# A change to a kernel

A Trainium2 kernel in raw Bass. Each change is traced through the code before it is run; then its result is given, and at the end why.

## The inputs

The reference program's inputs, by name, type and shape:

~~~text
L0_attn_x: float32 [16, 256, 128]
L0_attn_Wq: float32 [128, 128]
L0_attn_Wk: float32 [128, 128]
L0_attn_Wv: float32 [128, 128]
L0_attn_Wo: float32 [128, 128]
L0_ffn_Wr: float32 [8, 128]
L0_ffn_A: float32 [8, 64, 128]
L0_ffn_Bw: float32 [8, 128, 64]
L1_attn_Wq: float32 [128, 128]
L1_attn_Wk: float32 [128, 128]
L1_attn_Wv: float32 [128, 256]
L1_attn_Wg: float32 [128, 256]
L1_attn_Wo: float32 [256, 128]
L1_attn_gn_weight: float32 [64]
L1_ffn_Wqkv: float32 [6, 128, 3072]
L1_ffn_q_scale: float32 [6, 64]
L1_ffn_k_scale: float32 [6, 64]
L1_ffn_Wo: float32 [6, 1024, 128]
L1_ffn_ln_g: float32 [6, 128]
L1_ffn_ln_b: float32 [6, 128]
L1_ffn_W1: float32 [6, 128, 682]
L1_ffn_b1: float32 [6, 682]
L1_ffn_W2: float32 [6, 341, 128]
L1_ffn_b2: float32 [6, 128]
~~~

## The kernel

This version passes the check below. Parts that the changes do not touch are left out, as marked.

~~~python
from contextlib import ExitStack
import numpy as np
import concourse.bass as bass
from concourse import mybir
F32 = mybir.dt.float32
BF16 = mybir.dt.bfloat16
ALU = mybir.AluOpType
ACT = mybir.ActivationFunctionType
AX = mybir.AxisListType.X
P = 128
B, T, D = 16, 256, 128
PAD = 40
TILES = T // P
NEG = -1e30
EPS = 1e-5
# ... lines 16 to 21 stand in the diff
E, R = 8, 64
EC = E * R // P
RH, RK, RV = 4, 32, 64
DEPTH, WH, WD, WIN = 6, 16, 64, 32
INNER = WH * WD
HALF = 8
STEPS = TILES * (WH // HALF)
NPAIR = HALF // 2
NWIN = P // WIN
# ... lines 31 to 37 stand in the diff
r_xcopy r_qk0 r_qk1 r_v r_g r_taken0 r_taken1 r_rotated r_vtaken r_gtaken r_scored r_decayed r_summed r_squared
r_ssq r_logged r_inv r_evicted r_ratio r_gated r_wo r_added r_cleared
w_shifted0 w_shifted1 w_fused w_fused_taken0 w_fused_taken1 w_qk w_q_squared w_k_squared w_k_rotated w_q_rotated w_sums w_guarded
# ... lines 41 to 45 left out
def passed(count):
    return count + 1
# ... lines 48 to 52 left out
def program(nc, h, out):
    def sb(name, shape):
        return nc.alloc_sbuf_tensor(name, shape, F32)
    sems = {}
    def sem(name):
        if name not in sems:
            sems[name] = nc.alloc_semaphore(name)
        return sems[name]
# ... lines 61 to 66 stand in the diff
    banks = nc.alloc_psum_tensor("banks", [P, 8, 512], F32)
    a_w = sb("a_w", [P, 4, P])
    a_hm = sb("a_hm", [P, 4])
    a_mask = sb("a_mask", [P, P])
    e_wr = sb("e_wr", [P, E])
# ... lines 72 to 74 left out
    e_before = sb("e_before", [B, E, E])
# ... lines 76 to 83 left out
    w_v = sb("w_v", [P, WH // 2, P])
    w_o = sb("w_o", [P, WH // 2, P])
    w_base = sb("w_base", [P, 2 * TILES, 2 * WD])
    w_scl = sb("w_scl", [P, 2 * WD])
    w_tab = sb("w_tab", [P, 2 * TILES, 2 * WD])
# ... lines 89 to 92 left out
    def load_all(sp):
        loaded = sem("loaded")
        n_loads = [0]
        def load(dst, src):
            sp.dma_start(dst, src).then_inc(loaded, 16)
            n_loads[0] += 1
        for dst, name in ((ident, "ident"), (a_w, "a_w"), (a_hm, "a_hm"), (a_mask, "a_mask"),
                          (e_wr, "e_wr"), (e_a, "e_a"), (e_b, "e_b"), (e_spread, "e_spread"),
                          (r_w, "r_w"), (r_wv, "r_wv"), (r_wg, "r_wg"), (r_wo, "r_wo"),
                          (r_tab, "r_tab"), (r_gn, "r_gn"), (r_decay, "r_decay"), (w_base, "w_base"),
                          (w_mask, "w_mask")):
            load(dst[:], h[name])
        load(e_before[:], h["e_before"].partition_broadcast(B))
        load_window_weights(sp, sem("w_weights"), h, 0, w_qk, w_v, w_o, w_scl)
        sp.wait_ge(loaded, 16 * n_loads[0])
    def count(eng, part):
        for name in COUNTED[part::4]:
            eng.sem_inc(sem(name), 1)
# ... lines 111 to 116 stand in the diff
        @block.tensor
        def _(pe):
            count(pe, 0)
# ... lines 120 to 126 left out
        @block.vector
        def _(dve):
            nc.vector.memset(mean_w[:], 1.0 / D)
# ... lines 130 to 158 stand in the diff
            def _(sp):
# ... lines 160 to 203 stand in the diff
    WIDE = 40
    xa = [sb(f"a_x{i}", [P, T]) for i in range(2)]
    kT = [sb(f"a_kT{i}", [P, T]) for i in range(2)]
# ... lines 207 to 216 left out
    S = {n: sem("a_" + n) for n in (
        "cleared xcopy proj qmasked vproj vtaken scored masked copied maxed centred0 centred1 exped turned "
        "taken valued logged inverse odone wo_done added").split()}
# ... lines 220 to 236 left out
    with nc.Block() as block:
        @block.gpsimd
        def _(pool):
            def copy(b, k):
                pool.wait_ge(S["vproj"], passed(b - 1))
                pool.sem_inc(sem("gate"), 1)
                nc.gpsimd.tensor_copy(xa[k][:], norm[:, bass.ds(b * T, T)]).then_inc(S["xcopy"], 1)
            for b in range(2):
                nc.gpsimd.tensor_copy(xa[b][:], norm[:, b * T:(b + 1) * T]).then_inc(S["xcopy"], 1)
# ... lines 246 to 261 left out
        def _(pe):
# ... lines 263 to 275 left out
            def iteration(j, k, b, n, live, more):
                j2, j3 = (j - 2) % ROUNDS, (j - 3) % ROUNDS
                k3 = k if j == 3 else 1 - k
                def turn(part):
# ... lines 280 to 288 left out
                if live(0):
                    if j == 0:
                        pe.wait_ge(S["qmasked"], passed(b + 1))
                    if live(1):
                        pe.wait_ge(S["copied"], passed(n(1)))
# ... lines 294 to 346 left out
        def _(dve):
# ... lines 348 to 355 left out
            def iteration(j, k, b, n, live, more):
                if j == 2 and live(10):
                    add(b - 2, k)
                if live(1):
# ... lines 360 to 364 left out
                    dve.wait_ge(S["copied"], passed(n(1)))
# ... lines 366 to 379 left out
                if live(4) and j == 3:
                    dve.wait_ge(S["inverse"], passed(b))
                    if live(8):
                        dve.wait_ge(S["wo_done"], passed(b - 1))
                    nc.vector.tensor_tensor(oT[:], banks[:, 7 - k, 0:T], rtotal[:], ALU.mult).then_inc(S["odone"], 1)
# ... lines 385 to 388 left out
        def _(act):
            nc.scalar.preload_act_table_set("natural_log_exp_and_others")
            def take_queries_keys(b, k):
                act.wait_ge(S["proj"], passed(b + 1))
                nc.scalar.activation(kT[k][:], banks[:, 7 - k, T:2 * T], ACT.Copy)
                for r in range(ROUNDS):
                    last = nc.scalar.activation(qm[k][:, r, :], banks[:, 7 - k, 0:T], ACT.Copy,
                                                scale=head_mask[:, r:r + 1])
# ... lines 397 to 403 left out
            def invert(b, k):
                act.wait_ge(S["valued"], passed(b * ROUNDS))
                nc.scalar.activation(rtotal[:], banks[:, 6 + k, T:2 * T], ACT.Ln).then_inc(S["logged"], 1)
                act.wait_ge(S["logged"], passed(b))
                nc.scalar.activation(rtotal[:], rtotal[:], ACT.Exp, scale=-1.0).then_inc(S["inverse"], 1)
            def iteration(j, k, b, n, live, more):
                j1, j2 = (j - 1) % ROUNDS, (j - 2) % ROUNDS
                def take(part):
                    act.wait_ge(S["turned"], passed(n(2) * 3 - 2 + part))
                    nc.scalar.activation(prT[j2 % 2][:].rearrange("p s a q -> p (s a q)")[:, part * 512:(part + 1) * 512],
                                         banks[:, 4 + part % 2, :], ACT.Copy).then_inc(S["taken"], 1)
# ... lines 415 to 423 left out
                if live(0):
                    act.wait_ge(S["masked"], passed(n(0)))
                    nc.scalar.activation(sc[j % 2][:, :, P:2 * P], banks[:, 0:4, P:2 * P], ACT.Copy)\
                        .then_inc(S["copied"], 1)
                if live(1):
                    act.wait_ge(S["centred0"], passed(n(1) * 2))
                    act.wait_ge(S["centred1"], passed(n(1)))
                    nc.scalar.activation(columns(pr[j1 % 2]), columns(sc[j1 % 2]), ACT.Exp, scale=A_SCALE)\
# ... lines 432 to 437 left out
                    take_values(b + 1, 1 - k)
            act.wait_ge(S["cleared"], passed(5))
            take_queries_keys(0, 0)
# ... lines 441 to 451 stand in the diff
    lg = sb("e_lg", [B, E])
    top = sb("e_top", [B, 1])
    ahead = sb("e_ahead", [B, E, E])
# ... lines 455 to 458 left out
    G = {n: sem("e_" + n) for n in (
        "first_mean first_centred first_squared first_var first_logged first_inverse first_scaled logits "
        "copied topped compared tied untied led counted ranked lowered exped kept summed inverted gates").split()}
    def chunk(buf, c):
        return buf[:, c * CH:(c + 1) * CH]
    def of(buf):
# ... lines 465 to 484 stand in the diff
                        .then_inc(G["first_var"], 1)
                if c >= BEHIND:
                    variance(c - BEHIND)
                if c == 3:
                    pe.wait_ge(G["first_scaled"], 1)
                    nc.tensor.matmul(banks[0:B, side, 2 * B:2 * B + E], first[:], wr[:], start=True, stop=True)\
                        .then_inc(G["logits"], 1)
            for c in range(NCH - BEHIND, NCH):
# ... lines 493 to 517 stand in the diff
            dve.wait_ge(G["copied"], 1)
# ... lines 519 to 538 stand in the diff
            dve.wait_ge(G["ranked"], 1)
            dve.wait_ge(G["exped"], 1)
            nc.vector.tensor_tensor(ex[:], ex[:], rank[:], ALU.mult).then_inc(G["kept"], 1)
            scale(4)
            dve.wait_ge(G["kept"], 1)
            nc.vector.tensor_reduce(tot[:], ex[:], AX, ALU.add).then_inc(G["summed"], 1)
            scale(5)
            dve.wait_ge(G["summed"], 1)
            nc.vector.reciprocal(tot[:], tot[:]).then_inc(G["inverted"], 1)
            scale(6)
            dve.wait_ge(G["inverted"], 1)
            nc.vector.tensor_scalar(gates[:], ex[:], tot[:], None, ALU.mult).then_inc(G["gates"], 1)
# ... lines 551 to 561 stand in the diff
                .then_inc(G["first_logged"], 1)
# ... lines 563 to 575 stand in the diff
    gcol = sb("e_gcol", [P, EC, B])
    bg = [sb(f"e_bg{i}", [P, EC, P]) for i in range(2)]
    wb = [sb(f"e_wb{i}", [P, P]) for i in range(2)]
# ... lines 579 to 590 left out
    with nc.Block() as block:
        @block.tensor
        def _(pe):
# ... lines 594 to 608 left out
            nc.tensor.transpose(banks[0:E, 5, 0:B], gates[:], ident[0:B, 0:B]).then_inc(turned, 1)
# ... lines 610 to 616 left out
        def _(dve):
            def scale(b, k):
                nc.vector.tensor_tensor(bg[k][:], eb[:], gcol[:, :, bass.ds(b, 1)].broadcast_to([P, EC, P]),
                                        ALU.mult).then_inc(gated, 1)
# ... lines 621 to 642 left out
def retention(nc, sem, sb, xT, norm, banks, eps_col, w, wv, wg, wo, gn, tab, decay):
# ... lines 644 to 652 left out
    inverse = sb("r_inverse", [P, 2, T])
# ... lines 654 to 656 left out
    S = {n: sem("r_" + n) for n in (
        "xcopy qk0 qk1 v g taken0 taken1 rotated vtaken gtaken scored decayed summed squared ssq logged inv evicted ratio "
        "gated wo added cleared").split()}
# ... lines 660 to 670 left out
    with nc.Block() as block:
        @block.gpsimd
        def _(pool):
            def iteration(i, k, live):
                if live(0):
                    pool.wait_ge(S["g"], passed(i))
                    pool.sem_inc(sem("gate"), 1)
                    nc.gpsimd.tensor_copy(xa[:], norm[:, bass.ds(i * T, T)]).then_inc(S["xcopy"], 1)
                if live(2):
# ... lines 680 to 682 left out
                    nc.gpsimd.tensor_tensor(ratio[:], g[k][:], inverse[:], ALU.mult).then_inc(S["ratio"], 1)
# ... lines 684 to 689 left out
        def _(pe):
            def iteration(i, k, live):
                if live(0):
# ... lines 693 to 703 left out
                    if live(2):
                        pe.wait_ge(S["logged"], passed(i - 1))
# ... lines 706 to 752 left out
                if live(2):
# ... lines 754 to 761 left out
                    last.then_inc(S["wo"], 1)
                if live(1):
                    pe.wait_ge(S["squared"], passed(i))
                    if live(0):
                        pe.wait_ge(S["vtaken"], passed(i + 1))
                    else:
                        pe.wait_ge(S["logged"], passed(i - 1))
# ... lines 769 to 773 left out
        def _(dve):
# ... lines 775 to 778 left out
            nc.vector.tensor_scalar(wo[:], wo[:], gn[:], None, ALU.mult).then_inc(S["cleared"], 1)
            def iteration(i, k, live):
                if live(0):
# ... lines 782 to 784 left out
                    nc.vector.tensor_tensor(rot[:], flat(QA), tab[:, 0, :, :], ALU.mult).then_inc(S["taken0"], 1)
# ... lines 786 to 788 left out
                    nc.vector.tensor_tensor(rot2[:], flat(QB), tab[:, 1, :, :], ALU.mult).then_inc(S["taken1"], 1)
                if live(2):
                    dve.wait_ge(S["ratio"], passed(i - 1))
                    dve.wait_ge(S["evicted"], passed(i - 1))
                    dve.wait_ge(S["wo"], passed(i - 2))
                    nc.vector.tensor_tensor(oT[:], o[k][:], ratio[:], ALU.mult).then_inc(S["gated"], 1)
# ... lines 795 to 805 left out
                if live(2):
                    dve.wait_ge(S["wo"], passed(i - 1))
# ... lines 808 to 811 left out
        def _(act):
            def iteration(i, k, live):
                if live(2):
                    act.wait_ge(S["ssq"], passed(i - 1))
                    nc.scalar.activation(logs[:], banks[:, VB, :], ACT.Ln, bias=eps_col[:]).then_inc(S["logged"], 1)
                    act.wait_ge(S["logged"], passed(i - 1))
# ... lines 818 to 833 left out
                if live(1):
# ... lines 835 to 837 left out
                    nc.scalar.activation(squares[:], o[1 - k][:].rearrange("p a t -> p (a t)"), ACT.Square).then_inc(S["squared"], 1)
            pipeline(act, iteration)
@scoped
def layers(nc, sem, sb, h, xT, spare0, spare1, banks, ident, wqk, wv, wo, wvo, base, scl, tab, mask, w1, w2, col,
# ... lines 842 to 871 left out
    inverse = sb("m_inverse_std", [P, PER * TILES])
    power = sb("m_power", [P, PER * TILES])
    nm = [slot(spare1, MG + 3 + k) for k in range(2)]
    S = {n: sem("w_" + n) for n in (
        "weights mlp_weights shifted0 shifted1 fused fused_taken0 fused_taken1 qk q_squared k_squared k_rotated q_rotated sums "
        "guarded logged rnorm added normed turned q_turned k_turned u_made u_taken edged scored masked maxed centred "
        "exped totalled total_logged inverse weighted p_turned p_taken valued y_taken y_turned residual ready tabled").split()}
# ... lines 879 to 913 left out
    with nc.Block() as block:
# ... lines 915 to 936 left out
        def _(pool):
# ... lines 938 to 943 left out
            def one_layer(layer):
# ... lines 945 to 955 left out
                def invert(c):
                    pool.wait_ge(M["varied"], passed(layer * NCH + c + 1))
                    pool.sem_inc(sem("gate"), 1)
                    nc.gpsimd.tensor_tensor(inverse[:], spread[:], power[:], ALU.pow).then_inc(M["inverse"], 1)
# ... lines 960 to 999 left out
        def _(pe):
# ... lines 1001 to 1030 left out
            def one_layer(layer):
# ... lines 1032 to 1083 left out
                def iteration(j, seq, n, live, final):
# ... lines 1085 to 1091 left out
                    def turn(i):
# ... lines 1093 to 1099 left out
                    def values(a):
                        pe.wait_ge(S["u_taken"], passed((n(0) - 1) * 2 + a))
                        pe.sem_inc(sem("gate"), 1)
                        for w in (2 * a, 2 * a + 1):
                            lo = (w - 2 * a) * 2 * P
                            for g in range(NPAIR):
                                first = hh * HALF + 2 * g
# ... lines 1107 to 1111 left out
                    def turn_probabilities():
# ... lines 1113 to 1116 left out
                        for i in range(4):
                            chunk = probabilities(pr[j3 % 2], i % 2).rearrange("p (a n) -> p a n", n=P)[:, i // 2]
                            last = nc.tensor.transpose(banks[:, 3, i * P:(i + 1) * P], chunk, ident[:])
                        last.then_inc(S["p_turned"], 1)
                    def apply_probabilities():
# ... lines 1122 to 1131 left out
                        for i in range(4):
                            par, half = i // 2, i % 2
                            for w in range(NWIN):
# ... lines 1135 to 1142 left out
                                chunk = 2 * par + (1 - half)
# ... lines 1144 to 1216 left out
                def chunk(c, k):
                    turn_stream(c + 1, 1 - k)
                    up(c, k, 0)
                    up(c, k, 1)
                    down(c - 1, 1 - k, (0,))
                    up(c, k, 2)
                    turn_back(c + 1)
                    down(c - 1, 1 - k, (1, 2))
# ... lines 1225 to 1248 left out
        def _(dve):
# ... lines 1250 to 1256 left out
            def first(layer):
                for i, squared, rotated in ((1, "k_squared", "k_rotated"), (0, "q_squared", "q_rotated")):
                    dve.wait_ge(S[squared], passed(layer * N + 1))
# ... lines 1260 to 1268 left out
            def one_layer(layer):
# ... lines 1270 to 1284 left out
                def apply(c, early=False):
                    dve.wait_ge(M["inverse"], passed(done + c + 1))
# ... lines 1287 to 1307 left out
                def iteration(j, seq, n, live, final):
                    t, j2 = j // 2, (j - 2) % STEPS
                    tail = not live(0)
                    def rotate(i, name):
                        src = banks[:, i, :].rearrange("p (h d) -> p h d", d=WD)
                        for cs, dst in ((0, t1), (1, t2)):
                            nc.vector.tensor_tensor(
                                dst[j % 2][:, i * C:(i + 1) * C].rearrange("p (h d) -> p h d", d=WD), src,
                                tab[:, 2 * t + cs, i * WD:(i + 1) * WD].unsqueeze(1).broadcast_to([P, HALF, WD]),
                                ALU.mult).then_inc(S[name], 1)
                    if live(2):
# ... lines 1319 to 1329 left out
                        for par in range(2):
                            nc.vector.tensor_tensor(
                                pr[j2 % 2][:, :, par * NPAIR:(par + 1) * NPAIR].rearrange("p a g r -> p g a r"),
                                heads[:, par], mx[j2 % 2][:, par * NPAIR:(par + 1) * NPAIR].unsqueeze(2).unsqueeze(3)
                                .broadcast_to([P, NPAIR, 2, WIN]), ALU.subtract).then_inc(S["centred"], 1)
# ... lines 1335 to 1369 left out
                def chunk(c, k):
                    measure(c + 1)
                    hidden(c, k, 0)
                    apply(c + 1)
                    hidden(c, k, 1)
                    hidden(c, k, 2)
                    add_chunk(c - 1, 1 - k)
# ... lines 1377 to 1397 left out
        def _(act):
            def take_fused(turn):
                for par in range(2):
                    act.wait_ge(S["fused"], passed(turn * 4 + par + 1))
                    nc.scalar.activation(fused_weights(par, 0), fused_bank(par), ACT.Copy).then_inc(S["fused_taken0"], 1)
# ... lines 1403 to 1408 left out
            def first(layer):
                for i, squared in ((1, "k_squared"), (0, "q_squared")):
                    act.wait_ge(S["qk"], passed(layer * N * 2 + 2 - i))
                    nc.scalar.activation(sq[:, i].rearrange("p h d -> p (h d)"), banks[:, i, :], ACT.Square)\
                        .then_inc(S[squared], 1)
                first_values(layer, 0)
                act.wait_ge(S["sums"], passed(layer * N + 1))
                nc.scalar.activation(lg[:], ss[0][:], ACT.Relu, bias=floor[:, 0:1]).then_inc(S["guarded"], 1)
                act.wait_ge(S["guarded"], passed(layer * N + 1))
                nc.scalar.activation(lg[:], lg[:], ACT.Ln, scale=65536.0, bias=floor[:, 1:2]).then_inc(S["logged"], 1)
                act.wait_ge(S["logged"], passed(layer * N + 1))
                nc.scalar.activation(rn[0][:], lg[:], ACT.Exp, scale=-0.5).then_inc(S["rnorm"], 1)
# ... lines 1421 to 1426 left out
            def one_layer(layer):
# ... lines 1428 to 1438 left out
                def iteration(j, seq, n, live, final):
# ... lines 1440 to 1471 left out
                    def exponential():
                        act.wait_ge(S["centred"], passed(n(2) * 2))
                        p = pr[j2 % 2][:].rearrange("p a h r -> p (a h r)")
                        nc.scalar.activation(p, p, ACT.Exp).then_inc(S["exped"], 1)
# ... lines 1476 to 1485 left out
                    if live(0):
                        act.wait_ge(S["sums"], passed(n(0)))
                        nc.scalar.activation(lg[:], ss[j % 2][:], ACT.Relu, bias=floor[:, 0:1]).then_inc(S["guarded"], 1)
                        act.wait_ge(S["guarded"], passed(n(0)))
                        nc.scalar.activation(lg[:], lg[:], ACT.Ln, scale=65536.0, bias=floor[:, 1:2])\
                            .then_inc(S["logged"], 1)
                        act.wait_ge(S["logged"], passed(n(0)))
                        nc.scalar.activation(rn[j % 2][:], lg[:], ACT.Exp, scale=-0.5).then_inc(S["rnorm"], 1)
                    if live(2):
                        act.wait_ge(S["totalled"], passed(n(2)))
                        nc.scalar.activation(tot[j2 % 2][:], tot[j2 % 2][:], ACT.Ln).then_inc(S["total_logged"], 1)
                        act.wait_ge(S["total_logged"], passed(n(2)))
                        nc.scalar.activation(rl[j2 % 2][:], tot[j2 % 2][:], ACT.Exp, scale=-1.0).then_inc(S["inverse"], 1)
# ... lines 1499 to 1524 left out
                def chunk(c, k):
                    gelu(c, k, 0)
                    gelu(c, k, 1)
                    gelu(c, k, 2)
                    finish(c + 1, 1 - k)
                pairs(act, chunk)
# ... lines 1531 to 1538 left out
                if layer + 1 < DEPTH:
                    nc.scalar.preload_act_table_set("natural_log_exp_and_others")
                    first(layer + 1)
            act.wait_ge(S["ready"], passed(3))
            act.wait_ge(M["residual"], passed(1))
            shift(0, 0)
            nc.scalar.preload_act_table_set("natural_log_exp_and_others")
# ... lines 1546 to 1584 stand in the diff
                                                wo[rows, part * 4 + g, :], start=True, stop=True)
# ... lines 1586 to 1604 stand in the diff
                scale(c)
            for par in range(2):
                dve.wait_ge(fused, passed(2 + par + 1))
                nc.vector.tensor_copy(fused_weights(1, par), fused_bank(1, par)).then_inc(taken1, 1)
# ... lines 1609 to 1624 stand in the diff
def load_window_weights(sp, weights, h, layer, wqk, wv, wo, scl):
    def of(name):
        return h[name][bass.ds(layer, 1)] if not isinstance(layer, int) else h[name][layer:layer + 1]
    sp.dma_start(wqk[:], of("w_qk").squeeze(0)).then_inc(weights, 16)
    sp.dma_start(wv[:], of("w_v").squeeze(0)).then_inc(weights, 16)
    sp.dma_start(wo[:], of("w_o").squeeze(0)).then_inc(weights, 16)
    sp.dma_start(scl[:], of("w_scl").broadcast_to([P, 2 * WD])).then_inc(weights, 16)
def arranged(x, **w):
    f = np.float32
    h = {k: np.asarray(v) for k, v in w.items()}
# ... lines 1635 to 1640 stand in the diff
    t["a_mask"] = np.where(p[None] <= p[:, None], 0, NEG).astype(f)
    t["e_wr"] = h["L0_ffn_Wr"].T
    t["e_a"] = h["L0_ffn_A"].reshape(EC, P, D).transpose(1, 0, 2)
    t["e_b"] = h["L0_ffn_Bw"].transpose(0, 2, 1).reshape(EC, P, D).transpose(1, 0, 2)
    t["e_spread"] = (np.arange(E * R)[None] // R == np.arange(E)[:, None]).astype(f)
    t["e_before"] = (np.arange(E)[None] < np.arange(E)[:, None]).astype(f)
    def swapped(m):
        return m.reshape(D, RH, 2, RK // 2)[:, :, ::-1].reshape(D, RH * RK)
    t["r_w"] = np.stack([h["L1_attn_Wq"], swapped(h["L1_attn_Wq"]), h["L1_attn_Wk"], swapped(h["L1_attn_Wk"])], 1)
    t["r_wv"], t["r_wg"] = h["L1_attn_Wv"], h["L1_attn_Wg"]
    t["r_wo"] = h["L1_attn_Wo"].reshape(2, P, D).transpose(1, 0, 2)
    t["r_gn"] = np.tile(h["L1_attn_gn_weight"], 2)[:, None]
    freq = (f(1) / f(10000) ** (np.arange(0, RK, 2, dtype=f) / f(RK))).astype(f)
    ang = (np.arange(T, dtype=f)[None] * freq[:, None]).astype(f)
    cos, sin = np.tile(np.cos(ang), (2 * RH, 1)), np.tile(np.concatenate([-np.sin(ang), np.sin(ang)]), (RH, 1))
    both = np.stack([cos, sin], 1)
    t["r_tab"] = np.stack([both * f(RK ** -0.5), both], 2).astype(f)
# ... lines 1658 to 1665 left out
    scale = ((half + f(0.4 * WD)) / f(1.4 * WD)).astype(f)[None] ** power[:, None]
    cos, sin = np.cos(ang), np.sin(ang)
    tab = np.stack([np.stack([np.concatenate([cos * m, cos * m], 1) for m in (scale * f(8 * 256), 256 / scale)], 1),
# ... lines 1669 to 1672 left out
    first = seen & ((j >= WIN) | (p[:, None] >= WIN))
# ... lines 1674 to 1703 left out
~~~

## The check

Each version is built for the chip and then run in the instruction-level simulator with its race detector on. The run must end, and the outputs must be finite and agree with the reference within bounds. A version can fail by a data race, a semaphore race, a deadlock, NaN or inf, wrong values, a read of memory that it has not written, or a refusal by the build. The simulator fills memory that was never written with NaN and refuses most reads of bytes that still belong to an earlier tile.

## Change 1, to the kernel above

~~~diff
--- before.py
+++ after.py
@@ -16,6 +16,10 @@
 CH = 512
 NCH = B * T // CH
 BEHIND = 2
+CENTRED = 5
+FUSED = (3, 4, 7, 5)
+COPIED = (1, 3, 5)
+DIRECT = (0, 2, 4, 6, 7)
 PER = CH // T
 AH, AD = 16, 8
 A_SCALE = 1.0 / float(np.sqrt(np.float32(AD)))
@@ -31,7 +35,7 @@
 MLP = 341
 MC, MG = 114, 3
 COUNTED = """
-ln_mean ln_centred ln_squared ln_var ln_logged ln_inverse ln_scaled
+ln_copied ln_pooled ln_centred ln_squared ln_var ln_logged ln_inverse ln_scaled
 a_cleared a_xcopy a_proj a_qmasked a_vproj a_vtaken a_scored a_masked a_copied a_maxed a_centred0
 a_centred1 a_exped a_turned a_taken a_valued a_logged a_inverse a_odone a_wo_done a_added
 e_gated e_mixed e_made e_applied e_added
@@ -61,6 +65,7 @@
     xT = sb("xT", [P, B + 1, PAD + T])
     ident = sb("ident", [P, P])
     mean_w = sb("mean_w", [P, P])
+    centre_w = sb("centre_w", [P, P])
     norm = sb("norm", [P, B * T])
     logv = sb("logv", [P, B * T])
     eps_col = sb("eps_col", [P, 1])
@@ -111,6 +116,7 @@
     with nc.Block() as block:
         @block.sync
         def _(sp):
+            sp.dma_start(centre_w[:], h["centre_w"]).then_inc(sem("centre_loaded"), 16)
             for i, b in enumerate(range(0, B, 4)):
                 sp.dma_start(xT[:, b:b + 4, PAD:], h["x"][:, b:b + 4, :]).then_inc(sem(f"x_loaded{i}"), 16)
             sp.sem_inc(sem("m_residual"), NCH)
@@ -130,29 +136,37 @@
             nc.vector.memset(eps_col[:], EPS)
             nc.vector.memset(xT[:, :, 0:PAD], 0.0)
             nc.vector.memset(xT[:, B, PAD:], 0.0)
-    layer_norm(nc, sem, 0, xT, norm, logv, mean_w, eps_col, banks, load_all)
+    layer_norm(nc, sem, 0, xT, norm, logv, centre_w, mean_w, eps_col, banks, load_all)
     head_attention(nc, sem, xT, norm, banks, ident, a_w, a_hm, a_mask)
     e_gates = sb("e_gates", [B, E])
-    expert_norm(nc, sem, xT, norm, logv, mean_w, eps_col, banks, e_wr, e_before, e_gates)
+    expert_norm(nc, sem, xT, norm, logv, centre_w, mean_w, eps_col, banks, e_wr, e_before, e_gates)
     experts(nc, sem, xT, norm, banks, ident, e_a, e_b, e_spread, e_gates)
-    layer_norm(nc, sem, 2, xT, norm, logv, mean_w, eps_col, banks)
+    layer_norm(nc, sem, 2, xT, norm, logv, centre_w, mean_w, eps_col, banks)
     retention(nc, sem, xT, norm, banks, eps_col, r_w, r_wv, r_wg, r_wo, r_gn, r_tab, r_decay)
     kept = sb("kept", [P, B, T])
     w_vo = sb("w_vo", [P, WH, P])
-    enter_layers(nc, sem, xT, norm, logv, mean_w, eps_col, banks, kept, w_v, w_o, w_vo, w_base, w_scl, w_tab)
+    enter_layers(nc, sem, xT, norm, logv, centre_w, mean_w, eps_col, banks, kept, w_v, w_o, w_vo, w_base, w_scl, w_tab)
     layers(nc, sem, h, xT, norm, logv, banks, ident, w_qk, w_v, w_o, w_vo, w_base, w_scl, w_tab,
            w_mask, m_w1, m_w2, m_col, kept, out)
-def layer_norm(nc, sem, turn, xT, norm, logv, mean_w, eps_col, banks, loads=None):
-    mean_in, centred = sem("ln_mean"), sem("ln_centred")
-    squared, var_in, logged = sem("ln_squared"), sem("ln_var"), sem("ln_logged")
-    inverse, scaled = sem("ln_inverse"), sem("ln_scaled")
+def layer_norm(nc, sem, turn, xT, norm, logv, centre_w, mean_w, eps_col, banks, loads=None):
+    centred, squared, var_in = sem("ln_centred"), sem("ln_squared"), sem("ln_var")
+    logged, inverse, scaled = sem("ln_logged"), sem("ln_inverse"), sem("ln_scaled")
+    copied, pooled = sem("ln_copied"), sem("ln_pooled")
     done = NCH * turn
+    def in_copied(c):
+        return len(COPIED) * turn + COPIED.index(c) + 1
+    def in_direct(c):
+        return len(DIRECT) * turn + DIRECT.index(c) + 1
     def chunk(buf, c):
         return buf[:, c * CH:(c + 1) * CH]
     def of(buf):
         return buf.rearrange("p (b t) -> p b t", b=PER)
     def stream(c):
         return xT[:, c * PER:(c + 1) * PER, PAD:PAD + T]
+    def centred_bank(c):
+        return banks[:, c % CENTRED, :]
+    def variance_bank(c):
+        return banks[:, CENTRED + c % (8 - CENTRED), :]
     with nc.Block() as block:
         if loads:
             @block.sync
@@ -160,44 +174,71 @@
                 loads(sp)
         @block.tensor
         def _(pe):
+            def centre(c):
+                if c >= CENTRED:
+                    pe.wait_ge(scaled, passed(done + c + 1 - CENTRED))
+                nc.tensor.matmul(of(centred_bank(c)), centre_w[:], stream(c), start=True, stop=True).then_inc(centred, 1)
             def variance(c):
-                pe.wait_ge(squared, passed(done + c + 1))
-                nc.tensor.matmul(banks[:, c, :], mean_w[:], chunk(logv, c), start=True, stop=True).then_inc(var_in, 1)
+                if c in COPIED:
+                    pe.wait_ge(pooled, passed(in_copied(c)))
+                else:
+                    pe.wait_ge(squared, passed(in_direct(c)))
+                if c >= 8 - CENTRED:
+                    pe.wait_ge(logged, passed(done + c + 1 - (8 - CENTRED)))
+                nc.tensor.matmul(variance_bank(c), mean_w[:], chunk(logv, c), start=True, stop=True).then_inc(var_in, 1)
+            if loads:
+                pe.wait_ge(sem("centre_loaded"), 16)
             for c in range(NCH):
                 if loads:
                     pe.wait_ge(sem(f"x_loaded{c // 2}"), 16)
-                nc.tensor.matmul(of(banks[:, c, :]), mean_w[:], stream(c), start=True, stop=True).then_inc(mean_in, 1)
+                centre(c)
                 if c >= BEHIND:
                     variance(c - BEHIND)
             for c in range(NCH - BEHIND, NCH):
                 variance(c)
         @block.vector
         def _(dve):
+            def copy(c):
+                dve.wait_ge(centred, passed(done + c + 1))
+                nc.vector.tensor_copy(chunk(norm, c), centred_bank(c)).then_inc(copied, 1)
             def scale(c):
                 dve.wait_ge(inverse, passed(done + c + 1))
-                dve.wait_ge(centred, passed(done + c + 1))
-                nc.vector.tensor_tensor(chunk(norm, c), chunk(norm, c), chunk(logv, c), ALU.mult).then_inc(scaled, 1)
+                if c in COPIED:
+                    dve.wait_ge(copied, passed(in_copied(c)))
+                    source = chunk(norm, c)
+                else:
+                    source = centred_bank(c)
+                nc.vector.tensor_tensor(chunk(norm, c), source, chunk(logv, c), ALU.mult).then_inc(scaled, 1)
             for c in range(NCH):
-                dve.wait_ge(mean_in, passed(done + c + 1))
-                nc.vector.tensor_tensor(of(chunk(norm, c)), stream(c), of(banks[:, c, :]), ALU.subtract)\
-                    .then_inc(centred, 1)
+                if c in COPIED:
+                    copy(c)
                 if c >= 2 * BEHIND:
                     scale(c - 2 * BEHIND)
             for c in range(NCH - 2 * BEHIND, NCH):
                 scale(c)
         @block.gpsimd
         def _(pool):
-            for c in range(NCH):
-                pool.wait_ge(centred, passed(done + c + 1))
-                nc.gpsimd.tensor_tensor(chunk(logv, c), chunk(norm, c), chunk(norm, c), ALU.mult).then_inc(squared, 1)
+            for c in COPIED:
+                pool.wait_ge(copied, passed(in_copied(c)))
+                nc.gpsimd.tensor_tensor(chunk(logv, c), chunk(norm, c), chunk(norm, c), ALU.mult).then_inc(pooled, 1)
         @block.scalar
         def _(act):
+            def square(c):
+                act.wait_ge(centred, passed(done + c + 1))
+                nc.scalar.activation(chunk(logv, c), centred_bank(c), ACT.Square).then_inc(squared, 1)
+            def invert(c):
+                act.wait_ge(var_in, passed(done + c + 1))
+                nc.scalar.activation(chunk(logv, c), variance_bank(c), ACT.Ln, bias=eps_col[:]).then_inc(logged, 1)
+                act.wait_ge(logged, passed(done + c + 1))
+                nc.scalar.activation(chunk(logv, c), chunk(logv, c), ACT.Exp, scale=-0.5).then_inc(inverse, 1)
             nc.scalar.preload_act_table_set("natural_log_exp_and_others")
             for c in range(NCH):
-                act.wait_ge(var_in, passed(done + c + 1))
-                nc.scalar.activation(chunk(logv, c), banks[:, c, :], ACT.Ln, bias=eps_col[:]).then_inc(logged, 1)
-                act.wait_ge(logged, passed(done + c + 1))
-                nc.scalar.activation(chunk(logv, c), chunk(logv, c), ACT.Exp, scale=-0.5).then_inc(inverse, 1)
+                if c in DIRECT:
+                    square(c)
+                if c >= BEHIND:
+                    invert(c - BEHIND)
+            for c in range(NCH - BEHIND, NCH):
+                invert(c)
 @scoped
 def head_attention(nc, sem, sb, xT, norm, banks, ident, w, head_mask, mask):
     ROUNDS, LAG = 4, 3
@@ -441,11 +482,16 @@
             take_values(0, 0)
             pipeline(act, iteration)
 @scoped
-def expert_norm(nc, sem, sb, xT, norm, logv, mean_w, eps_col, banks, wr, before, gates):
-    mean_in, centred = sem("ln_mean"), sem("ln_centred")
-    squared, var_in, logged = sem("ln_squared"), sem("ln_var"), sem("ln_logged")
-    inverse, scaled = sem("ln_inverse"), sem("ln_scaled")
-    done = NCH
+def expert_norm(nc, sem, sb, xT, norm, logv, centre_w, mean_w, eps_col, banks, wr, before, gates):
+    centred, squared, var_in = sem("ln_centred"), sem("ln_squared"), sem("ln_var")
+    logged, inverse, scaled = sem("ln_logged"), sem("ln_inverse"), sem("ln_scaled")
+    copied, pooled = sem("ln_copied"), sem("ln_pooled")
+    turn = 1
+    done = NCH * turn
+    def in_copied(c):
+        return len(COPIED) * turn + COPIED.index(c) + 1
+    def in_direct(c):
+        return len(DIRECT) * turn + DIRECT.index(c) + 1
     first = sb("e_first", [P, B])
     spread2 = sb("e_first_squares", [P, B])
     deviation = sb("e_first_inverse", [P, B])
@@ -465,20 +511,31 @@
         return buf.rearrange("p (b t) -> p b t", b=PER)
     def stream(c):
         return xT[:, c * PER:(c + 1) * PER, PAD:PAD + T]
+    def centred_bank(c):
+        return banks[:, c % CENTRED, :]
+    def variance_bank(c):
+        return banks[:, CENTRED + c % (2), :]
     firsts = xT[:, 0:B, PAD]
     other, own = lg[:].unsqueeze(1).broadcast_to([B, E, E]), lg[:].unsqueeze(2).broadcast_to([B, E, E])
     side = NCH - 1
     with nc.Block() as block:
         @block.tensor
         def _(pe):
+            def centre(c):
+                if c >= CENTRED:
+                    pe.wait_ge(scaled, passed(done + c + 1 - CENTRED))
+                nc.tensor.matmul(of(centred_bank(c)), centre_w[:], stream(c), start=True, stop=True).then_inc(centred, 1)
             def variance(c):
-                pe.wait_ge(squared, passed(done + c + 1))
-                nc.tensor.matmul(banks[:, c, :], mean_w[:], chunk(logv, c), start=True, stop=True).then_inc(var_in, 1)
-            nc.tensor.matmul(banks[:, side, 0:B], mean_w[:], firsts, start=True, stop=True).then_inc(G["first_mean"], 1)
+                if c in COPIED:
+                    pe.wait_ge(pooled, passed(in_copied(c)))
+                else:
+                    pe.wait_ge(squared, passed(in_direct(c)))
+                if c >= 2:
+                    pe.wait_ge(logged, passed(done + c + 1 - (2)))
+                nc.tensor.matmul(variance_bank(c), mean_w[:], chunk(logv, c), start=True, stop=True).then_inc(var_in, 1)
+            nc.tensor.matmul(banks[:, side, 0:B], centre_w[:], firsts, start=True, stop=True).then_inc(G["first_mean"], 1)
             for c in range(NCH):
-                if c == side:
-                    pe.wait_ge(G["copied"], 1)
-                nc.tensor.matmul(of(banks[:, c, :]), mean_w[:], stream(c), start=True, stop=True).then_inc(mean_in, 1)
+                centre(c)
                 if c == 1:
                     pe.wait_ge(G["first_squared"], 1)
                     nc.tensor.matmul(banks[:, side, B:2 * B], mean_w[:], spread2[:], start=True, stop=True)\
@@ -493,25 +550,25 @@
                 variance(c)
         @block.vector
         def _(dve):
-            def centre(c):
-                dve.wait_ge(mean_in, passed(done + c + 1))
-                nc.vector.tensor_tensor(of(chunk(norm, c)), stream(c), of(banks[:, c, :]), ALU.subtract)\
-                    .then_inc(centred, 1)
+            def copy(c):
+                dve.wait_ge(centred, passed(done + c + 1))
+                nc.vector.tensor_copy(chunk(norm, c), centred_bank(c)).then_inc(copied, 1)
             def scale(c):
                 dve.wait_ge(inverse, passed(done + c + 1))
-                dve.wait_ge(centred, passed(done + c + 1))
-                nc.vector.tensor_tensor(chunk(norm, c), chunk(norm, c), chunk(logv, c), ALU.mult).then_inc(scaled, 1)
+                if c in COPIED:
+                    dve.wait_ge(copied, passed(in_copied(c)))
+                    source = chunk(norm, c)
+                else:
+                    source = centred_bank(c)
+                nc.vector.tensor_tensor(chunk(norm, c), source, chunk(logv, c), ALU.mult).then_inc(scaled, 1)
             dve.wait_ge(G["first_mean"], 1)
-            nc.vector.tensor_tensor(first[:], firsts, banks[:, side, 0:B], ALU.subtract).then_inc(G["first_centred"], 1)
+            nc.vector.tensor_copy(first[:], banks[:, side, 0:B]).then_inc(G["first_centred"], 1)
             dve.wait_ge(G["first_centred"], 1)
             nc.vector.tensor_tensor(spread2[:], first[:], first[:], ALU.mult).then_inc(G["first_squared"], 1)
-            centre(0)
-            centre(1)
-            centre(2)
+            copy(1)
             dve.wait_ge(G["first_inverse"], 1)
             nc.vector.tensor_tensor(first[:], first[:], deviation[:], ALU.mult).then_inc(G["first_scaled"], 1)
-            centre(3)
-            centre(4)
+            copy(3)
             dve.wait_ge(G["logits"], 1)
             nc.vector.tensor_copy(lg[:], banks[0:B, side, 2 * B:2 * B + E]).then_inc(G["copied"], 1)
             scale(0)
@@ -519,20 +576,18 @@
             nc.vector.tensor_reduce(top[:], lg[:], AX, ALU.max).then_inc(G["topped"], 1)
             nc.vector.tensor_tensor(ahead[:], other, own, ALU.is_gt).then_inc(G["compared"], 1)
             nc.vector.tensor_tensor(ties[:], other, own, ALU.is_equal).then_inc(G["tied"], 1)
-            centre(5)
+            copy(5)
             dve.wait_ge(G["topped"], 1)
             nc.vector.tensor_scalar(ex[:], lg[:], top[:], None, ALU.subtract).then_inc(G["lowered"], 1)
             scale(1)
             dve.wait_ge(G["tied"], 1)
             nc.vector.tensor_tensor(ties[:], ties[:], before[:], ALU.mult).then_inc(G["untied"], 1)
-            centre(6)
             dve.wait_ge(G["compared"], 1)
             dve.wait_ge(G["untied"], 1)
             nc.vector.tensor_tensor(ahead[:], ahead[:], ties[:], ALU.add).then_inc(G["led"], 1)
             scale(2)
             dve.wait_ge(G["led"], 1)
             nc.vector.tensor_reduce(rank[:], ahead[:], AX, ALU.add).then_inc(G["counted"], 1)
-            centre(7)
             dve.wait_ge(G["counted"], 1)
             nc.vector.tensor_scalar(rank[:], rank[:], 2.0, None, ALU.is_lt).then_inc(G["ranked"], 1)
             scale(3)
@@ -551,11 +606,19 @@
             scale(7)
         @block.gpsimd
         def _(pool):
-            for c in range(NCH):
-                pool.wait_ge(centred, passed(done + c + 1))
-                nc.gpsimd.tensor_tensor(chunk(logv, c), chunk(norm, c), chunk(norm, c), ALU.mult).then_inc(squared, 1)
+            for c in COPIED:
+                pool.wait_ge(copied, passed(in_copied(c)))
+                nc.gpsimd.tensor_tensor(chunk(logv, c), chunk(norm, c), chunk(norm, c), ALU.mult).then_inc(pooled, 1)
         @block.scalar
         def _(act):
+            def square(c):
+                act.wait_ge(centred, passed(done + c + 1))
+                nc.scalar.activation(chunk(logv, c), centred_bank(c), ACT.Square).then_inc(squared, 1)
+            def invert(c):
+                act.wait_ge(var_in, passed(done + c + 1))
+                nc.scalar.activation(chunk(logv, c), variance_bank(c), ACT.Ln, bias=eps_col[:]).then_inc(logged, 1)
+                act.wait_ge(logged, passed(done + c + 1))
+                nc.scalar.activation(chunk(logv, c), chunk(logv, c), ACT.Exp, scale=-0.5).then_inc(inverse, 1)
             nc.scalar.preload_act_table_set("natural_log_exp_and_others")
             act.wait_ge(G["first_var"], 1)
             nc.scalar.activation(deviation[:], banks[:, side, B:2 * B], ACT.Ln, bias=eps_col[:])\
@@ -563,13 +626,15 @@
             act.wait_ge(G["first_logged"], 1)
             nc.scalar.activation(deviation[:], deviation[:], ACT.Exp, scale=-0.5).then_inc(G["first_inverse"], 1)
             for c in range(NCH):
-                if c == 4:
+                if c == 6:
                     act.wait_ge(G["lowered"], 1)
                     nc.scalar.activation(ex[:], ex[:], ACT.Exp).then_inc(G["exped"], 1)
-                act.wait_ge(var_in, passed(done + c + 1))
-                nc.scalar.activation(chunk(logv, c), banks[:, c, :], ACT.Ln, bias=eps_col[:]).then_inc(logged, 1)
-                act.wait_ge(logged, passed(done + c + 1))
-                nc.scalar.activation(chunk(logv, c), chunk(logv, c), ACT.Exp, scale=-0.5).then_inc(inverse, 1)
+                if c in DIRECT:
+                    square(c)
+                if c >= BEHIND:
+                    invert(c - BEHIND)
+            for c in range(NCH - BEHIND, NCH):
+                invert(c)
 @scoped
 def experts(nc, sem, sb, xT, norm, banks, ident, ea, eb, spread, gates):
     gT = sb("e_gT", [E, B])
@@ -1546,39 +1611,59 @@
             first(0)
             for layer in range(DEPTH):
                 one_layer(layer)
-def enter_layers(nc, sem, xT, norm, logv, mean_w, eps_col, banks, kept, wv, wo, wvo, base, scl, tab):
-    mean_in, centred = sem("ln_mean"), sem("ln_centred")
-    squared, var_in, logged = sem("ln_squared"), sem("ln_var"), sem("ln_logged")
-    inverse, scaled = sem("ln_inverse"), sem("ln_scaled")
+def enter_layers(nc, sem, xT, norm, logv, centre_w, mean_w, eps_col, banks, kept, wv, wo, wvo, base, scl, tab):
     moved, weights, tabled = sem("moved"), sem("w_weights"), sem("w_tabled")
     fused, taken0, taken1 = sem("w_fused"), sem("w_fused_taken0"), sem("w_fused_taken1")
-    done = NCH * 3
+    centred, squared, var_in = sem("ln_centred"), sem("ln_squared"), sem("ln_var")
+    logged, inverse, scaled = sem("ln_logged"), sem("ln_inverse"), sem("ln_scaled")
+    copied, pooled = sem("ln_copied"), sem("ln_pooled")
+    turn = 3
+    done = NCH * turn
+    def in_copied(c):
+        return len(COPIED) * turn + COPIED.index(c) + 1
+    def in_direct(c):
+        return len(DIRECT) * turn + DIRECT.index(c) + 1
     def chunk(buf, c):
         return buf[:, c * CH:(c + 1) * CH]
     def of(buf):
         return buf.rearrange("p (b t) -> p b t", b=PER)
     def stream(c):
         return xT[:, c * PER:(c + 1) * PER, PAD:PAD + T]
+    def centred_bank(c):
+        return banks[:, c % CENTRED, :]
+    def variance_bank(c):
+        return banks[:, CENTRED + c % (8 - CENTRED), :]
     def fused_bank(part, par):
-        return banks[:, 2 * part + par, :].rearrange("p (g n) -> p g n", n=P)
+        return banks[:, FUSED[2 * part + par], :].rearrange("p (g n) -> p g n", n=P)
     def fused_weights(part, par):
         return wvo[:].rearrange("p (u g a) n -> p u a g n", u=2, a=2)[:, part, par]
     with nc.Block() as block:
         @block.tensor
         def _(pe):
+            def centre(c):
+                if c >= CENTRED:
+                    pe.wait_ge(scaled, passed(done + c + 1 - CENTRED))
+                nc.tensor.matmul(of(centred_bank(c)), centre_w[:], stream(c), start=True, stop=True).then_inc(centred, 1)
             def variance(c):
-                pe.wait_ge(squared, passed(done + c + 1))
-                nc.tensor.matmul(banks[:, c, :], mean_w[:], chunk(logv, c), start=True, stop=True).then_inc(var_in, 1)
+                if c in COPIED:
+                    pe.wait_ge(pooled, passed(in_copied(c)))
+                else:
+                    pe.wait_ge(squared, passed(in_direct(c)))
+                if c >= 8 - CENTRED:
+                    pe.wait_ge(logged, passed(done + c + 1 - (8 - CENTRED)))
+                nc.tensor.matmul(variance_bank(c), mean_w[:], chunk(logv, c), start=True, stop=True).then_inc(var_in, 1)
             for c in range(NCH):
-                nc.tensor.matmul(of(banks[:, c, :]), mean_w[:], stream(c), start=True, stop=True).then_inc(mean_in, 1)
+                centre(c)
                 if c >= BEHIND:
                     variance(c - BEHIND)
             for c in range(NCH - BEHIND, NCH):
                 variance(c)
             pe.wait_ge(weights, 64)
-            pe.wait_ge(logged, passed(done + 4))
+            pe.wait_ge(scaled, passed(done + 5))
             for part in range(2):
                 for par in range(2):
+                    if part:
+                        pe.wait_ge(logged, passed(done + 6 + par))
                     rows = slice(64 * par, 64 * par + 64)
                     for g in range(4):
                         last = nc.tensor.matmul(fused_bank(part, par)[:, g], wv[rows, part * 4 + g, :],
@@ -1586,19 +1671,24 @@
                     last.then_inc(fused, 1)
         @block.vector
         def _(dve):
+            def copy(c):
+                dve.wait_ge(centred, passed(done + c + 1))
+                nc.vector.tensor_copy(chunk(norm, c), centred_bank(c)).then_inc(copied, 1)
             def scale(c):
                 dve.wait_ge(inverse, passed(done + c + 1))
-                dve.wait_ge(centred, passed(done + c + 1))
                 dve.wait_ge(moved, c + 1)
-                nc.vector.tensor_tensor(stream(c), of(chunk(norm, c)), of(chunk(logv, c)), ALU.mult).then_inc(scaled, 1)
+                if c in COPIED:
+                    dve.wait_ge(copied, passed(in_copied(c)))
+                    source = chunk(norm, c)
+                else:
+                    source = centred_bank(c)
+                nc.vector.tensor_tensor(stream(c), of(source), of(chunk(logv, c)), ALU.mult).then_inc(scaled, 1)
             dve.wait_ge(weights, 64)
             nc.vector.tensor_tensor(tab[:], base[:], scl[:].unsqueeze(1).broadcast_to([P, 2 * TILES, 2 * WD]),
                                     ALU.mult).then_inc(tabled, 1)
             for c in range(NCH):
-                dve.wait_ge(mean_in, passed(done + c + 1))
-                nc.vector.tensor_tensor(of(chunk(norm, c)), stream(c), of(banks[:, c, :]), ALU.subtract)\
-                    .then_inc(centred, 1)
-                nc.vector.tensor_copy(kept[:, c * PER:(c + 1) * PER, :], stream(c)).then_inc(moved, 1)
+                if c in COPIED:
+                    copy(c)
                 if c >= 2 * BEHIND:
                     scale(c - 2 * BEHIND)
             for c in range(NCH - 2 * BEHIND, NCH):
@@ -1609,16 +1699,28 @@
         @block.gpsimd
         def _(pool):
             for c in range(NCH):
-                pool.wait_ge(centred, passed(done + c + 1))
-                nc.gpsimd.tensor_tensor(chunk(logv, c), chunk(norm, c), chunk(norm, c), ALU.mult).then_inc(squared, 1)
+                nc.gpsimd.tensor_copy(kept[:, c * PER:(c + 1) * PER, :], stream(c)).then_inc(moved, 1)
+                if c in COPIED:
+                    pool.wait_ge(copied, passed(in_copied(c)))
+                    nc.gpsimd.tensor_tensor(chunk(logv, c), chunk(norm, c), chunk(norm, c), ALU.mult).then_inc(pooled, 1)
         @block.scalar
         def _(act):
+            def square(c):
+                act.wait_ge(centred, passed(done + c + 1))
+                nc.scalar.activation(chunk(logv, c), centred_bank(c), ACT.Square).then_inc(squared, 1)
+            def invert(c):
+                act.wait_ge(var_in, passed(done + c + 1))
+                nc.scalar.activation(chunk(logv, c), variance_bank(c), ACT.Ln, bias=eps_col[:]).then_inc(logged, 1)
+                act.wait_ge(logged, passed(done + c + 1))
+                nc.scalar.activation(chunk(logv, c), chunk(logv, c), ACT.Exp, scale=-0.5).then_inc(inverse, 1)
             nc.scalar.preload_act_table_set("natural_log_exp_and_others")
             for c in range(NCH):
-                act.wait_ge(var_in, passed(done + c + 1))
-                nc.scalar.activation(chunk(logv, c), banks[:, c, :], ACT.Ln, bias=eps_col[:]).then_inc(logged, 1)
-                act.wait_ge(logged, passed(done + c + 1))
-                nc.scalar.activation(chunk(logv, c), chunk(logv, c), ACT.Exp, scale=-0.5).then_inc(inverse, 1)
+                if c in DIRECT:
+                    square(c)
+                if c >= BEHIND:
+                    invert(c - BEHIND)
+            for c in range(NCH - BEHIND, NCH):
+                invert(c)
             for par in range(2):
                 act.wait_ge(fused, passed(par + 1))
                 nc.scalar.activation(fused_weights(0, par), fused_bank(0, par), ACT.Copy).then_inc(taken0, 1)
@@ -1635,6 +1737,7 @@
     t = {}
     t["x"] = np.asarray(x).transpose(2, 0, 1)
     t["ident"] = np.eye(P, dtype=f)
+    t["centre_w"] = (np.eye(P) - 1.0 / P).astype(f)
     t["a_w"] = np.stack([h["L0_attn_" + n].T for n in ("Wq", "Wk", "Wv", "Wo")], 1)
     p = np.arange(P)
     t["a_hm"] = (p[:, None] // AD % 4 == np.arange(4)).astype(f)
~~~

### Trace

1. Inventory, in diff order.
   - Constants: `CENTRED = 5`, `FUSED`, `COPIED` (3 chunks), `DIRECT` (5 chunks).
   - `COUNTED`: `ln_mean` goes, `ln_copied` and `ln_pooled` come.
   - New SBUF `centre_w` [128,128], 512 B per partition, with a DMA on `centre_loaded`; the calls pass it on.
   - `layer_norm`: centred banks 0-4, variance banks 5-7. Squares are split between ScalarE (`squared`) and GpSimd (`pooled`).
   - `expert_norm`: the same, with variance banks 5 and 6 and side bank 7. `centre(0..7)` gives way to `copy(1)`, `copy(3)`, `copy(5)`; the ScalarE exponential moves from c==4 to c==6.
   - `enter_layers`: the same, the `kept` copy moves to GpSimd, fused banks become 3, 4, 7, 5.
   - `arranged`: `t["centre_w"]`.

2. Names and values. `centre_w` is I − 1/128, which is symmetric, so `lhsT.T @ rhs` gives x − mean. It is written by DMA, and the first read follows `pe.wait_ge(sem("centre_loaded"), 16)`, the full count of one DMA. Only TensorE reads it, in this and later blocks. The argument orders in the four calls match the definitions. How inputs are declared is not printed. SBUF growth is 512 B; the total cannot be formed.

3. Counts. `copied` and `pooled` rise by 3 per turn, `squared` by 5. `in_copied(5)` in turn 2 is 3·2+2+1 = 9, the ninth increment. `in_direct(7)` in turn 3 is 15+4+1 = 20, the last. Both new names are in `COUNTED`, so the offset in `passed` holds. `done` counts 8 per turn for `centred`, `var_in`, `logged`, `inverse`, `scaled`, each incremented once per chunk. Each counter is incremented by one engine in these blocks.

4. Does `layer_norm` deadlock on the five banks? TensorE at c=5 needs scaled 1. VectorE has done `copy(1)` and `copy(3)`, and at c=4 runs `scale(0)`, which needs inverse 1. ScalarE gives it at c=2 through `invert(0)`, fed by `variance(0)` issued at c=2. At c=5 VectorE's `copy(5)` needs `centre(5)`, which has just been released; `scale(1)` follows `invert(1)`. TensorE c=6 needs scaled 2, and c=7 needs scaled 3: `scale(2)` at VectorE c=6, from `variance(2)` at TensorE c=4. The tail `variance(6)` needs `square(6)`, issued before `invert(4)`; `invert(4)` needs `variance(4)`, issued at c=6 after `centre(6)`. No cycle.

5. Are the centred banks safe? Chunk 5 reuses bank 0, 6 bank 1, 7 bank 2. `centre(6)` waits for `scaled` of chunk 1. Chunk 1's bank readers are the VectorE copy only, and `scale(1)` waits `copied`. For chunk 0, ScalarE's Square and VectorE's `scale(0)` both read bank 0, a collision if they overlap; but `scale(0)` waits `inverse`, which follows Ln, which follows `var_in`, whose matmul waits `squared`. Ordered by completions.

6. Variance banks: `variance(3)` reuses bank 5 and waits logged 1, the Ln of chunk 0; `variance(7)` reuses bank 6 and waits logged 5, chunk 4. With two banks in `expert_norm`, `variance(2)` waits logged 1 and `variance(7)` waits logged 6, chunk 5. Correct.

7. `logv` and `norm`: Square or GpSimd writes `logv`, the matmul reads after `squared` or `pooled`, Ln overwrites after `var_in`, Exp in place waits `logged`, as same-engine reads after writes need. The in-place `scale` overwrites `norm` after GpSimd's read, through `pooled`, `var_in`, `inverse`. GpSimd touches only SBUF, as the Trainium skill's PSUM page requires; a VectorE `scale` has one PSUM input, within that page's limit.

8. `expert_norm`, side bank 7. The mean-removed first column goes to 0:16 and VectorE copies it out before `first_squared`. TensorE then writes 16:32; ScalarE reads it before `first_inverse`; logits are written after `first_scaled`, which follows that. Chunk matmuls no longer enter bank 7, so the removed `copied` wait on TensorE protects nothing now.

9. Does the interleaving hang? TensorE c=3 needs `pooled` of chunk 1: `copy(1)` stands before the wait for `first_inverse`, fine. Then `first_scaled` needs `first_inverse`, which ScalarE makes before any Square. TensorE c=5 needs `scale(0)`: VectorE reaches it after `logits`, issued at c=3, and inverse 1. TensorE then issues `centre(5)`, so `copy(5)` passes, then `lowered`, `scale(1)`.
   ScalarE at c=6 waits `lowered`, before which VectorE needs only `copy(5)` and `scale(0)`. By then ScalarE has done `invert(3)`, so scales up to chunk 3 can proceed. `centre(6)` needs `scale(1)`, `centre(7)` needs `scale(2)`: inverse 3 exists. `kept` needs `exped`, issued by then. No cycle. The removed `centre(6)` and `centre(7)` carried only `mean_in` waits; `led`, `counted`, `ranked` and `untied` keep their own.

10. `enter_layers`, moved copy. GpSimd reads `stream(c)` with no wait; the earlier block wrote it. `scale(c)` overwrites it only after `moved >= c+1` and after `inverse`, which implies the centring matmul has read it. GpSimd pauses at c=1 for `copied`, which VectorE gives before `scale(0)`; at c=5, `copy(5)` precedes `scale(1)`. No cycle. `moved` outside this function is not printed.

11. Could the fused matmuls hit a live bank? Bank 3 belongs to chunk 3, bank 4 to chunk 4, and `scaled` at done+5 covers both. Bank 7 served variance chunks 2 and 5: `logged` done+6 covers chunk 5. Bank 5 served 0, 3, 6: done+7 covers chunk 6. The `6 + par` arithmetic meets exactly these. The two row halves write different banks, so the skill's warning on row tiles sharing a bank is respected. Bank 7 and bank 5 are then read by VectorE after `fused`.

12. Square beside Ln and Exp: retention already mixes these three on ScalarE, and a set switch inserted by the build would alter time only. The variance gains `eps_col` before Ln, so no NaN source appears.

13. Weighing: no fault found. The riskiest new access is the fused matmul into bank 5, formerly variance chunk 6's bank, closed by `pe.wait_ge(logged, passed(done + 6 + par))`. What remains is unprinted space and input declaration. The forecast is a pass.

Verdict before the run: it passes the check (chance of passing: 90 in 100).

### Result

The version passed the check. It also gave the right result on a Trainium2 chip.

## Why change 1 passed

A near version failed with a data race:

~~~text
PsumBankConflict: PSUM bank conflict (core 0): DVE READ(banks) and the earlier PE WRITE(banks) both use PSUM bank 7, partitions 0-31, and nothing orders them: the earlier instruction is PE instruction #2427 and engine DVE is only synchronized with PE instructions through #2425.
Prior Instruction I-2756 :  PE Matmult wait:S[ln_squared]>=8 out=[dt.float32@banks_set+3584:[[4096, 128], [1, 512]]] in=[dt.float32@logv_set+1024:[[4096, 128], [1, 512]], dt.float32@mean_w_set:[[128, 128], [1, 128]]] start_tensor_calc=True stop_tensor_calc=True tile_size=(128, 128) tile_position=(0, 0)  update:S[ln_var]++1
[cut]
~~~

From that version to this one:

~~~diff
--- before.py
+++ after.py
@@ -515,5 +515,5 @@
         return banks[:, c % CENTRED, :]
     def variance_bank(c):
-        return banks[:, CENTRED + c % (8 - CENTRED), :]
+        return banks[:, CENTRED + c % (2), :]
     firsts = xT[:, 0:B, PAD]
     other, own = lg[:].unsqueeze(1).broadcast_to([B, E, E]), lg[:].unsqueeze(2).broadcast_to([B, E, E])
@@ -531,11 +531,9 @@
                 else:
                     pe.wait_ge(squared, passed(in_direct(c)))
-                if c >= 8 - CENTRED:
-                    pe.wait_ge(logged, passed(done + c + 1 - (8 - CENTRED)))
+                if c >= 2:
+                    pe.wait_ge(logged, passed(done + c + 1 - (2)))
                 nc.tensor.matmul(variance_bank(c), mean_w[:], chunk(logv, c), start=True, stop=True).then_inc(var_in, 1)
             nc.tensor.matmul(banks[:, side, 0:B], centre_w[:], firsts, start=True, stop=True).then_inc(G["first_mean"], 1)
             for c in range(NCH):
-                if c == 6:
-                    pe.wait_ge(G["copied"], 1)
                 centre(c)
                 if c == 1:
~~~

The tightest place is bank 7 in `expert_norm`. `side = NCH - 1` holds the centred first tokens, their variance and the logits there, and VectorE reads the logits with `nc.vector.tensor_copy(lg[:], banks[0:B, side, 2 * B:2 * B + E])`.

In the near version `variance_bank` was `CENTRED + c % (8 - CENTRED)`, so `variance(2)` also wrote bank 5 + 2 = 7. The message's write is that one: output offset 3584 = 7·512, input offset 1024 = 2·512, and `S[ln_squared]>=8`, which is `passed(in_direct(2))` = 5 + 1 + 1 + 1. TensorE issues logits, `centre(4)`, `variance(2)`, which fits #2425 to #2427. The reader is likely the logits copy, whose 16 partitions lie in 0-31 and which waits only for `logits`. The wait `if c == 6: pe.wait_ge(G["copied"], 1)` came after `variance(2)`, issued at c=4, so it ordered nothing there.

`CENTRED + c % (2)` keeps the variances in banks 5 and 6, the centred chunks keep to 0-4, and bank 7 has no chunk matmul; `logged` with distance 2 guards the reuse. In the old kernel, chunk 7 alone entered bank 7, after `if c == side` and the `copied` wait. The rule, any two engines on one bank and quadrant must be ordered, is stated by the Trainium skill's PSUM page, and the message reports one breach of it.

The trace in hindsight. The forecast was right. Step 8 decided it, with the two-bank count in step 6: "Chunk matmuls no longer enter bank 7". Step 13 ranked the fused matmul into bank 5 as riskiest, while the near run failed in bank 7.

Step 9 is false in "VectorE needs only `copy(5)` and `scale(0)`": before `lowered`, VectorE also waits for `first_inverse`, `logits`, `copied` and `topped`. The conclusion of no cycle stands.

Step 12, "retention already mixes these three", rests on left-out lines: Square and Ln are printed there, Exp is not.

The pass settles the open doubts about space and the declaration of `centre_w`.

To carry over. When matmul outputs are rotated over fewer PSUM banks, evaluate the bank formula for every chunk against any bank kept for side results, and check that each reader of that bank is ordered with the chunk that lands in it, not with a later one.
